# A change to a kernel

A Trainium2 kernel in raw Bass. Each change is traced through the code before it is run; then its result is given, and at the end why.

## The inputs

The reference program's inputs, by name, type and shape:

~~~text
r_dense: float32 [2048, 13]
r_sparse_idx: int32 [2048, 26]
L0_rec_emb_tables: float32 [26, 12500, 64]
L0_rec_dw1: float32 [13, 64]
L0_rec_db1: float32 [64]
L0_rec_dw2: float32 [64, 64]
L0_rec_db2: float32 [64]
L0_rec_ow1: float32 [2079, 512]
L0_rec_ob1: float32 [512]
L0_rec_ow2: float32 [512, 256]
L0_rec_ob2: float32 [256]
L0_rec_ow3: float32 [256, 128]
L0_rec_ob3: float32 [128]
L0_rec_ow4: float32 [128, 1]
L0_rec_ob4: float32 [1]
~~~

## The kernel

This version passes the check below.

~~~python
from contextlib import ExitStack
import numpy as np
import concourse.bass as bass
from concourse import mybir
F32 = mybir.dt.float32
I32 = mybir.dt.int32
U32 = mybir.dt.uint32
ALU = mybir.AluOpType
ACT = mybir.ActivationFunctionType
P = 128
TILES = 2
GROUPS = [(0, 4), (4, 8), (8, 12), (12, 13)]
def kernel_body(
    nc: bass.Bass,
    dense_t: bass.AP,
    idx: bass.AP,
    row_base: bass.AP,
    table: bass.AP,
    dw1: bass.AP,
    dw2: bass.AP,
    ow1: bass.AP,
    ow1_pairs: bass.AP,
    ow2: bass.AP,
    ow3: bass.AP,
    ow4: bass.AP,
    biases: bass.AP,
    ident: bass.AP,
    out: bass.AP,
    V: int,
):
    ND, B = dense_t.shape
    D = dw1.shape[1]
    H1, H2, H3 = ow1.shape[1], ow2.shape[1], ow3.shape[1]
    N = TILES * P
    MACROS = B // N
    NF = idx.shape[2] // TILES
    NP = NF // 2
    SLOTS = NF + 1
    NDELTA = (SLOTS - 1) // 2
    QUAD = 32
    PC = 3
    PR = SLOTS // PC * NDELTA
    M1, M2 = H1 // P, H2 // P
    CHUNK = 512
    COLS = TILES * NF
    assert SLOTS % PC == 0 and PR <= P and 2 * D == P and H3 == P and GROUPS[-1][1] == NP
    with ExitStack() as ctx:
        def sb(name, shape, dt=F32):
            return ctx.enter_context(nc.sbuf_tensor(name, shape, dt))
        def psum(name, shape):
            return ctx.enter_context(nc.psum_tensor(name, shape, F32))
        def sem(name):
            return ctx.enter_context(nc.semaphore(name))
        tr_ps = psum("tr_ps", [P, 2, CHUNK])
        l1_ps = psum("l1_ps", [P, 2, CHUNK])
        gram_ps = psum("gram_ps", [P, 2 * TILES, CHUNK])
        idx_raw = sb("idx_raw", [P, MACROS, COLS], I32)
        base_sb = sb("base_sb", [P, COLS], I32)
        wrap = sb("wrap", [P, MACROS, COLS])
        idx_f = sb("idx_f", [P, MACROS, COLS])
        all_rows = sb("all_rows", [P, (MACROS + 1) * COLS], U32)
        rows = sb("rows", [P, TILES, NF], U32)
        emb = sb("emb", [P, TILES, NP, 2 * D])
        feat = sb("feat", [P, QUAD, N])
        gram_b = sb("gram_b", [P, TILES, SLOTS + NDELTA, QUAD])
        pairs_b = sb("pairs_b", [P, TILES, SLOTS, NDELTA])
        pairs = sb("pairs", [PR, PC, N])
        dense_sb = sb("dense_sb", [ND, B])
        dense_h = sb("dense_h", [D, B])
        dense_e = sb("dense_e", [D, B])
        dw1_sb = sb("dw1_sb", [ND, D])
        dw2_sb = sb("dw2_sb", [D, D])
        w1_sb = sb("w1_sb", [P, NP, H1])
        w1d_sb = sb("w1d_sb", [D, H1])
        w1p_sb = sb("w1p_sb", [PR, PC, H1])
        w2_sb = sb("w2_sb", [P, M1, H2])
        w3_sb = sb("w3_sb", [P, M2, H3])
        w4_sb = sb("w4_sb", [P, 1])
        bias_sb = sb("bias_sb", [P, 10])
        ident_sb = sb("ident_sb", [P, P])
        h1 = sb("h1", [P, M1, N])
        h2 = sb("h2", [P, M2, N])
        h3 = sb("h3", [P, N])
        y = sb("y", [1, B])
        OB1, OB2, OB3 = 0, M1, M1 + M2
        DB1, DB2, OB4 = OB3 + 1, OB3 + 2, OB3 + 3
        idx_in = sem("idx_in")
        gather_turn = sem("gather_turn")
        gram_turn = sem("gram_turn")
        dense_w_in = sem("dense_w_in")
        ident_in = sem("ident_in")
        w1_in = [sem(f"w1_in{n}") for n in range(len(GROUPS))]
        w1x_in = sem("w1x_in")
        w234_in = sem("w234_in")
        gathered = [[sem(f"gathered{t}_{n}") for n in range(NP)] for t in range(TILES)]
        out_stored = sem("out_stored")
        idx_step = sem("idx_step")
        rows_done = sem("rows_done")
        rows_in = sem("rows_in")
        zeros_in = sem("zeros_in")
        gram_turned = sem("gram_turned")
        dve_evac = sem("dve_evac")
        h1_dve = sem("h1_dve")
        h2_dve = sem("h2_dve")
        h3_ready = sem("h3_ready")
        dense_h_ready = sem("dense_h_ready")
        dense_e_ready = sem("dense_e_ready")
        dense_in = sem("dense_in")
        act_evac = sem("act_evac")
        gram_ext = sem("gram_ext")
        pairs_picked = sem("pairs_picked")
        h1_act = sem("h1_act")
        h2_act = sem("h2_act")
        y_ready = sem("y_ready")
        dense1_done = sem("dense1_done")
        dense2_done = sem("dense2_done")
        transposed = sem("transposed")
        gram_done = sem("gram_done")
        pairs_done = sem("pairs_done")
        l1_done = sem("l1_done")
        l2_done = sem("l2_done")
        l3_done = sem("l3_done")
        l4_done = sem("l4_done")
        TR_A, TR_B = [1, 2, 3, 4], [5, 6, 7, 8]
        EV_A, EV_B = [1, 1, 2, 2], [3, 3, 5, 4]
        EV_PAIRS = [4, 5]
        TR_N, EV_N = 8, 5
        w1_dram = ow1[D:D + NP * P, :].rearrange("(k p) n -> p k n", p=P)
        block = ctx.enter_context(nc.Block())
        @block.sync
        def _(sp):
            sp.dma_start(idx_raw[:], idx).then_inc(idx_in, 16)
            sp.dma_start(base_sb[:], row_base).then_inc(idx_in, 16)
            sp.dma_start(ident_sb[:], ident).then_inc(ident_in, 16)
            for n, (a, b) in enumerate(GROUPS):
                sp.dma_start(w1_sb[:, a:b, :], w1_dram[:, a:b, :]).then_inc(w1_in[n], 16)
            sp.dma_start(w1d_sb[:], ow1[0:D, :]).then_inc(w1x_in, 16)
            sp.dma_start(w1p_sb[:], ow1_pairs.rearrange("(c r) n -> r c n", r=PR)).then_inc(w1x_in, 16)
            sp.dma_start(w2_sb[:], ow2.rearrange("(k p) n -> p k n", p=P)).then_inc(w234_in, 16)
            sp.dma_start(w3_sb[:], ow3.rearrange("(k p) n -> p k n", p=P)).then_inc(w234_in, 16)
            sp.dma_start(w4_sb[:], ow4).then_inc(w234_in, 16)
            sp.wait_ge(y_ready, MACROS)
            sp.dma_start(out.rearrange("b o -> o b"), y[:]).then_inc(out_stored, 16)
            sp.wait_ge(out_stored, 16)
        @block.gpsimd
        def _(pool):
            def gather(t):
                for k in range(NP):
                    for e in range(2):
                        c = 2 * k + e
                        pool.indirect_dma_start(
                            out=emb[:, t, k, e * D:(e + 1) * D], out_offset=None, in_=table,
                            in_offset=bass.IndirectOffsetOnAxis(ap=rows[:, t, c:c + 1], axis=0),
                        ).then_inc(gathered[t][k], 16)
            with pool.Fori(0, MACROS) as m:
                for t in range(TILES):
                    pool.wait_ge(rows_in, m * TILES + t + 1)
                    pool.sem_inc(gather_turn, 1)
                    gather(t)
        @block.vector
        def _(dve):
            def next_rows(m, t):
                nc.vector.tensor_copy(rows[:, t, :], all_rows[:, bass.ds(m * COLS + t * NF, NF)]).then_inc(rows_in, 1)
            dve.wait_ge(idx_in, 32)
            step = 0
            for a, b in ((0, 1), (1, MACROS)):
                r, w, f = idx_raw[:, a:b, :], wrap[:, a:b, :], idx_f[:, a:b, :]
                base = base_sb[:].rearrange("p (o c) -> p o c", o=1).to_broadcast([P, b - a, COLS])
                nc.vector.tensor_scalar(w, r, 0.0, float(V), ALU.is_lt, ALU.mult).then_inc(idx_step, 1)
                dve.wait_ge(idx_step, step + 1)
                nc.vector.tensor_tensor(f, r, w, ALU.add).then_inc(idx_step, 1)
                dve.wait_ge(idx_step, step + 2)
                nc.vector.tensor_scalar(w, f, 0.0, float(V - 1), ALU.max, ALU.min).then_inc(idx_step, 1)
                dve.wait_ge(idx_step, step + 3)
                nc.vector.tensor_tensor(all_rows[:, a * COLS:b * COLS].rearrange("p (m c) -> p m c", c=COLS),
                                        w, base, ALU.add).then_inc(rows_done, 1)
                step += 3
                if a == 0:
                    dve.wait_ge(rows_done, 1)
                    for t in range(TILES):
                        next_rows(0, t)
            nc.vector.memset(all_rows[:, MACROS * COLS:], 0).then_inc(rows_done, 1)
            nc.vector.memset(feat[0:D, SLOTS:QUAD, :], 0.0).then_inc(zeros_in, 1)
            def evac_features(m, t, n):
                a, b = GROUPS[n]
                cols = slice(t * P, (t + 1) * P)
                src = tr_ps[:, n % 2, 0:(b - a) * P].rearrange("p (k c) -> p k c", c=P)
                dve.wait_ge(transposed, m * TR_N + (TR_A, TR_B)[t][n])
                nc.vector.tensor_copy(feat[:, a:b, cols], src)
                nc.vector.tensor_copy(feat[0:D, NP + a:NP + b, cols], src[D:P]).then_inc(dve_evac, 1)
            def turn_gram(m, t):
                dve.wait_ge(gram_done, m * TILES + t + 1)
                src = gram_ps[:, 2 * t:2 * t + 2, :].rearrange("p k (j g) -> p g (k j)", g=QUAD)[:, 0:SLOTS, :]
                nc.vector.transpose(gram_b[:, t, 0:SLOTS, :], src).then_inc(gram_turned, 1)
            def small_layers(m):
                dve.wait_ge(l2_done, (m + 1) * M2)
                nc.vector.tensor_scalar(h2[:, 1, :], gram_ps[:, 1, 0:N], bias_sb[:, OB2 + 1:OB2 + 2], 0.0,
                                        ALU.add, ALU.max).then_inc(h2_dve, 1)
                dve.wait_ge(l3_done, m + 1)
                nc.vector.tensor_scalar(h3[:], gram_ps[:, 2, 0:N], bias_sb[:, OB3:OB3 + 1], 0.0,
                                        ALU.add, ALU.max).then_inc(h3_ready, 1)
            def body(m, before):
                evac_features(m, 0, 1)
                if before is not None:
                    small_layers(before)
                evac_features(m, 0, 3)
                next_rows(m + 1, 0)
                turn_gram(m, 0)
                evac_features(m, 1, 1)
                evac_features(m, 1, 3)
                next_rows(m + 1, 1)
                turn_gram(m, 1)
                dve.wait_ge(pairs_done, m * TILES + 2)
                nc.vector.tensor_copy(pairs[:, :, P:2 * P],
                                      tr_ps[0:PR, 1, 0:PC * P].rearrange("p (c b) -> p c b", b=P)).then_inc(dve_evac, 1)
                dve.wait_ge(l1_done, m * 2 + 2)
                for j in (2, 3):
                    last = nc.vector.tensor_scalar(h1[:, j, :], l1_ps[:, 1, (j - 2) * N:(j - 1) * N],
                                                   bias_sb[:, OB1 + j:OB1 + j + 1], 0.0, ALU.add, ALU.max)
                last.then_inc(h1_dve, 1)
            dve.wait_ge(dense_w_in, 4 * 16)
            dve.wait_ge(rows_done, 3)
            body(0, None)
            with dve.Fori(1, MACROS) as m:
                body(m, m - 1)
            small_layers(MACROS - 1)
        @block.scalar
        def _(act):
            act.dma_start(bias_sb[:], biases).then_inc(dense_w_in, 16)
            act.dma_start(dense_sb[:], dense_t).then_inc(dense_w_in, 16)
            act.dma_start(dw1_sb[:], dw1).then_inc(dense_w_in, 16)
            act.dma_start(dw2_sb[:], dw2).then_inc(dense_w_in, 16)
            act.wait_ge(dense_w_in, 4 * 16)
            for c in range(B // CHUNK):
                cols = slice(c * CHUNK, (c + 1) * CHUNK)
                act.wait_ge(dense1_done, c + 1)
                nc.scalar.activation(dense_h[:, cols], gram_ps[0:D, c, :], ACT.Relu,
                                     bias=bias_sb[0:D, DB1:DB1 + 1]).then_inc(dense_h_ready, 1)
            for c in range(B // CHUNK):
                cols = slice(c * CHUNK, (c + 1) * CHUNK)
                act.wait_ge(dense2_done, c + 1)
                nc.scalar.activation(dense_e[:, cols], gram_ps[0:D, c, :], ACT.Relu,
                                     bias=bias_sb[0:D, DB2:DB2 + 1]).then_inc(dense_e_ready, 1)
            act.wait_ge(dense_e_ready, B // CHUNK)
            def evac_features(m, t, n):
                a, b = GROUPS[n]
                cols = slice(t * P, (t + 1) * P)
                src = tr_ps[:, n % 2, 0:(b - a) * P].rearrange("p (k c) -> p k c", c=P)
                act.wait_ge(transposed, m * TR_N + (TR_A, TR_B)[t][n])
                nc.scalar.copy(feat[:, a:b, cols], src)
                nc.scalar.copy(feat[0:D, NP + a:NP + b, cols], src[D:P]).then_inc(act_evac, 1)
            def pick_pairs(m, t):
                act.wait_ge(gram_turned, m * TILES + t + 1)
                nc.scalar.copy(gram_b[:, t, SLOTS:SLOTS + NDELTA, SLOTS - NDELTA:SLOTS],
                               gram_b[:, t, 0:NDELTA, SLOTS - NDELTA:SLOTS]).then_inc(gram_ext, 1)
                act.wait_ge(gram_ext, m * TILES + t + 1)
                flat = gram_b[:, t, :, :].rearrange("p g f -> p (g f)")
                src = bass.AP(tensor=flat.tensor, offset=flat.offset + QUAD,
                              ap=[flat.ap[0], [QUAD + 1, SLOTS], [QUAD, NDELTA]])
                nc.scalar.copy(pairs_b[:, t, :, :], src).then_inc(pairs_picked, 1)
            def hidden2(m):
                act.wait_ge(l2_done, m * M2 + 1)
                nc.scalar.activation(h2[:, 0, :], gram_ps[:, 0, 0:N], ACT.Relu,
                                     bias=bias_sb[:, OB2:OB2 + 1]).then_inc(h2_act, 1)
            def result(m):
                act.wait_ge(l4_done, m + 1)
                nc.scalar.activation(y[0:1, bass.ds(m * N, N)], gram_ps[0:1, 3, 0:N], ACT.Identity,
                                     bias=bias_sb[0:1, OB4:OB4 + 1]).then_inc(y_ready, 1)
            def body(m, before):
                evac_features(m, 0, 0)
                nc.scalar.copy(feat[0:D, NF, :], dense_e[:, bass.ds(m * N, N)]).then_inc(dense_in, 1)
                if before is not None:
                    hidden2(before)
                evac_features(m, 0, 2)
                if before is not None:
                    result(before)
                pick_pairs(m, 0)
                evac_features(m, 1, 0)
                act.wait_ge(pairs_done, m * TILES + 1)
                nc.scalar.copy(pairs[:, :, 0:P],
                               tr_ps[0:PR, 0, 0:PC * P].rearrange("p (c b) -> p c b", b=P)).then_inc(act_evac, 1)
                evac_features(m, 1, 2)
                pick_pairs(m, 1)
                act.wait_ge(l1_done, m * 2 + 1)
                for j in (0, 1):
                    last = nc.scalar.activation(h1[:, j, :], l1_ps[:, 0, j * N:(j + 1) * N], ACT.Relu,
                                                bias=bias_sb[:, OB1 + j:OB1 + j + 1])
                last.then_inc(h1_act, 1)
            body(0, None)
            with act.Fori(1, MACROS) as m:
                body(m, m - 1)
            hidden2(MACROS - 1)
            result(MACROS - 1)
        @block.tensor
        def _(pe):
            pe.wait_ge(dense_w_in, 4 * 16)
            for c in range(B // CHUNK):
                nc.tensor.matmul(gram_ps[0:D, c, :], dw1_sb[:], dense_sb[:, c * CHUNK:(c + 1) * CHUNK],
                                 start=True, stop=True).then_inc(dense1_done, 1)
            for c in range(B // CHUNK):
                pe.wait_ge(dense_h_ready, c + 1)
                nc.tensor.matmul(gram_ps[0:D, c, :], dw2_sb[:], dense_h[:, c * CHUNK:(c + 1) * CHUNK],
                                 start=True, stop=True).then_inc(dense2_done, 1)
            pe.wait_ge(ident_in, 16)
            def transposes(m, t, n):
                evac = (act_evac, dve_evac)[n % 2]
                before = {(0, 0): 0, (0, 1): 0, (0, 2): EV_A[0], (0, 3): EV_A[1],
                          (1, 0): EV_A[2], (1, 1): EV_A[3], (1, 2): EV_PAIRS[0], (1, 3): EV_B[1]}[t, n]
                pe.wait_ge(evac, m * EV_N + before)
                a, b = GROUPS[n]
                for k in range(a, b):
                    pe.wait_ge(gathered[t][k], m * 32 + 32)
                    last = nc.tensor.transpose(tr_ps[:, n % 2, (k - a) * P:(k - a + 1) * P], emb[:, t, k, :],
                                               ident_sb[:])
                last.then_inc(transposed, 1)
            def layer1(w, x, first=False, last=False):
                for j in range(M1):
                    mm = nc.tensor.matmul(l1_ps[:, j // 2, (j % 2) * N:(j % 2 + 1) * N], w[:, j * P:(j + 1) * P], x,
                                          start=first and j % 2 == 0, stop=last, skip_group_check=True)
                    if last and j % 2 == 1:
                        mm.then_inc(l1_done, 1)
            def features1(m, a, b):
                for n, (ga, gb) in enumerate(GROUPS):
                    if max(a, ga) < min(b, gb):
                        pe.wait_ge((act_evac, dve_evac)[n % 2], m * EV_N + EV_B[n])
                    for k in range(max(a, ga), min(b, gb)):
                        layer1(w1_sb[:, k, :], feat[:, k, :])
            def gram(m, t):
                pe.sem_inc(gram_turn, 1)
                for j in range(QUAD):
                    for q in range(P // QUAD):
                        s = t * P + q * QUAD + j
                        c = j % 16 * QUAD
                        mm = nc.tensor.matmul(gram_ps[q * QUAD:(q + 1) * QUAD, 2 * t + j // 16, c:c + SLOTS],
                                              feat[0:D, :, s], feat[0:D, 0:SLOTS, s], start=True, stop=True)
                mm.then_inc(gram_done, 1)
            def turn_pairs(m, t):
                pe.wait_ge(pairs_picked, m * TILES + t + 1)
                pe.wait_ge((act_evac, dve_evac)[t], m * EV_N + EV_PAIRS[t] - 1)
                flat = pairs_b[:, t, :, :].rearrange("p f d -> p (f d)")
                for c in range(PC):
                    mm = nc.tensor.transpose(tr_ps[0:PR, t, c * P:(c + 1) * P], flat[:, c * PR:(c + 1) * PR],
                                             ident_sb[:])
                mm.then_inc(pairs_done, 1)
            def layer2(m):
                pe.wait_ge(h1_act, m + 1)
                pe.wait_ge(h1_dve, m + 1)
                for j in range(M2):
                    for k in range(M1):
                        mm = nc.tensor.matmul(gram_ps[:, j, 0:N], w2_sb[:, k, j * P:(j + 1) * P], h1[:, k, :],
                                              start=(k == 0), stop=(k == M1 - 1))
                    mm.then_inc(l2_done, 1)
            def layer3(m):
                pe.wait_ge(h2_act, m + 1)
                pe.wait_ge(h2_dve, m + 1)
                for k in range(M2):
                    mm = nc.tensor.matmul(gram_ps[:, 2, 0:N], w3_sb[:, k, :], h2[:, k, :],
                                          start=(k == 0), stop=(k == M2 - 1))
                mm.then_inc(l3_done, 1)
            def layer4(m):
                pe.wait_ge(h3_ready, m + 1)
                nc.tensor.matmul(gram_ps[0:1, 3, 0:N], w4_sb[:], h3[:], start=True, stop=True).then_inc(l4_done, 1)
            def body(m, before):
                transposes(m, 0, 0)
                transposes(m, 0, 1)
                if before is not None:
                    layer2(before)
                transposes(m, 0, 2)
                transposes(m, 0, 3)
                if before is not None:
                    layer3(before)
                pe.wait_ge(dense_in, m + 1)
                pe.wait_ge(act_evac, m * EV_N + EV_A[2])
                pe.wait_ge(dve_evac, m * EV_N + EV_A[3])
                gram(m, 0)
                if before is not None:
                    layer4(before)
                transposes(m, 1, 0)
                transposes(m, 1, 1)
                pe.wait_ge(h1_act, m)
                pe.wait_ge(h1_dve, m)
                layer1(w1d_sb[:], feat[0:D, NF, :], first=True)
                features1(m, 0, 4)
                turn_pairs(m, 0)
                features1(m, 4, 7)
                transposes(m, 1, 2)
                features1(m, 7, 10)
                transposes(m, 1, 3)
                features1(m, 10, 11)
                if before is not None:
                    pe.wait_ge(y_ready, m)
                pe.wait_ge(dve_evac, m * EV_N + EV_B[3])
                gram(m, 1)
                features1(m, 11, 12)
                turn_pairs(m, 1)
                features1(m, 12, 13)
                pe.wait_ge(dve_evac, m * EV_N + EV_PAIRS[1])
                for c in range(PC):
                    layer1(w1p_sb[:, c, :], pairs[:, c, :], last=(c == PC - 1))
            pe.wait_ge(zeros_in, 1)
            for s in w1_in:
                pe.wait_ge(s, 16)
            pe.wait_ge(w1x_in, 32)
            pe.wait_ge(w234_in, 48)
            body(0, None)
            with pe.Fori(1, MACROS) as m:
                body(m, m - 1)
            layer2(MACROS - 1)
            layer3(MACROS - 1)
            layer4(MACROS - 1)
def pair_rows(slots, deltas, emb_of_slot):
    n = len(emb_of_slot)
    number = {}
    for f in range(n):
        for g in range(f + 1, n):
            number[f, g] = len(number)
    order = []
    for s in range(slots):
        for d in range(1, deltas + 1):
            f, g = emb_of_slot[s], emb_of_slot[(s + d) % slots]
            order.append(number[min(f, g), max(f, g)])
    return order
def kernel(**inputs):
    import numpy as _np
    import concourse.bacc as _bacc
    from concourse import mybir as _mybir
    from concourse.bass_utils import run_bass_kernel_spmd as _run
    x = {k.removeprefix("L0_rec_"): _np.asarray(v) for k, v in inputs.items()}
    NF, V, D = x["emb_tables"].shape
    B = x["r_dense"].shape[0]
    NP, SLOTS = NF // 2, NF + 1
    macros = B // (TILES * P)
    idx = x["r_sparse_idx"].reshape(macros, TILES, P, NF).transpose(2, 0, 1, 3).reshape(P, macros, TILES * NF)
    emb_of_slot = [2 * k + 1 for k in range(NP)] + [2 * k + 2 for k in range(NP)] + [0]
    ow1_pairs = x["ow1"][SLOTS * D:][_np.array(pair_rows(SLOTS, NF // 2, emb_of_slot))]
    biases = _np.zeros((P, 10), _np.float32)
    biases[:, 0:4] = x["ob1"].reshape(4, P).T
    biases[:, 4:6] = x["ob2"].reshape(2, P).T
    biases[:, 6] = x["ob3"]
    biases[0:D, 7] = x["db1"]
    biases[0:D, 8] = x["db2"]
    biases[0, 9] = x["ob4"][0]
    row_base = _np.tile(_np.arange(NF, dtype=_np.int32) * V, (P, TILES))
    arrays = {
        "dense_t_dram": x["r_dense"].T,
        "idx_dram": idx,
        "row_base_dram": row_base,
        "table_dram": x["emb_tables"].reshape(NF * V, D),
        "dw1_dram": x["dw1"],
        "dw2_dram": x["dw2"],
        "ow1_dram": x["ow1"],
        "ow1_pairs_dram": ow1_pairs,
        "ow2_dram": x["ow2"],
        "ow3_dram": x["ow3"],
        "ow4_dram": x["ow4"],
        "biases_dram": biases,
        "ident_dram": _np.eye(P, dtype=_np.float32),
    }
    arrays = {k: _np.ascontiguousarray(v) for k, v in arrays.items()}
    nc = _bacc.Bacc("TRN2", target_bir_lowering=False, num_devices=1)
    args = [nc.dram_tensor(k, a.shape, _mybir.dt.from_np(a.dtype), kind="ExternalInput").ap()
            for k, a in arrays.items()]
    args.append(nc.dram_tensor("out_dram", (B, 1), F32, kind="ExternalOutput").ap())
    kernel_body(nc, *args, V)
    r = _run(nc, [arrays], core_ids=[0])
    return r.results[0]["out_dram"]
~~~

## The check

Each version is built for the chip and then run in the instruction-level simulator with its race detector on. The run must end, and the outputs must be finite and agree with the reference within bounds. A version can fail by a data race, a semaphore race, a deadlock, NaN or inf, wrong values, a read of memory that it has not written, or a refusal by the build. The simulator fills memory that was never written with NaN and refuses most reads of bytes that still belong to an earlier tile. The race detector takes semaphore waits and drains, with what follows from them, as order. Queue order serves between TensorE's matmuls and transposes, except in the row-tile case below; on another engine it does not order a compute instruction's write after an earlier compute instruction's read, whatever the distance. It also counts as data races, when nothing orders them, two engines on one PSUM bank and 32-partition quadrant, reads included; two matmuls from different row tiles of one tiling mode into one bank and quadrant; and two Pool instructions in which different Q7 cores both read or both write the same 16 partitions, the cores being counted from each operand's start partition. A wait on an engine's compute instruction covers its earlier compute instructions. Most reads of SBUF or PSUM bytes last written under another tensor's name are refused, padding included.

## Change 1, to the kernel above

~~~diff
--- before.py
+++ after.py
@@ -9,6 +9,7 @@
 ACT = mybir.ActivationFunctionType
 P = 128
 TILES = 2
+GRAM_PARTS = 8
 GROUPS = [(0, 4), (4, 8), (8, 12), (12, 13)]
 def kernel_body(
     nc: bass.Bass,
@@ -54,6 +55,7 @@
         tr_ps = psum("tr_ps", [P, 2, CHUNK])
         l1_ps = psum("l1_ps", [P, 2, CHUNK])
         gram_ps = psum("gram_ps", [P, 2 * TILES, CHUNK])
+        SMALL = 2
         idx_raw = sb("idx_raw", [P, MACROS, COLS], I32)
         base_sb = sb("base_sb", [P, COLS], I32)
         wrap = sb("wrap", [P, MACROS, COLS])
@@ -194,17 +196,17 @@
                 nc.vector.transpose(gram_b[:, t, 0:SLOTS, :], src).then_inc(gram_turned, 1)
             def small_layers(m):
                 dve.wait_ge(l2_done, (m + 1) * M2)
-                nc.vector.tensor_scalar(h2[:, 1, :], gram_ps[:, 1, 0:N], bias_sb[:, OB2 + 1:OB2 + 2], 0.0,
+                nc.vector.tensor_scalar(h2[:, 1, :], gram_ps[:, SMALL + 1, 0:N], bias_sb[:, OB2 + 1:OB2 + 2], 0.0,
                                         ALU.add, ALU.max).then_inc(h2_dve, 1)
                 dve.wait_ge(l3_done, m + 1)
-                nc.vector.tensor_scalar(h3[:], gram_ps[:, 2, 0:N], bias_sb[:, OB3:OB3 + 1], 0.0,
+                nc.vector.tensor_scalar(h3[:], gram_ps[:, SMALL, 0:N], bias_sb[:, OB3:OB3 + 1], 0.0,
                                         ALU.add, ALU.max).then_inc(h3_ready, 1)
             def body(m, before):
                 evac_features(m, 0, 1)
-                if before is not None:
-                    small_layers(before)
                 evac_features(m, 0, 3)
                 next_rows(m + 1, 0)
+                if before is not None:
+                    small_layers(before)
                 turn_gram(m, 0)
                 evac_features(m, 1, 1)
                 evac_features(m, 1, 3)
@@ -260,11 +262,11 @@
                 nc.scalar.copy(pairs_b[:, t, :, :], src).then_inc(pairs_picked, 1)
             def hidden2(m):
                 act.wait_ge(l2_done, m * M2 + 1)
-                nc.scalar.activation(h2[:, 0, :], gram_ps[:, 0, 0:N], ACT.Relu,
+                nc.scalar.activation(h2[:, 0, :], gram_ps[:, SMALL, 0:N], ACT.Relu,
                                      bias=bias_sb[:, OB2:OB2 + 1]).then_inc(h2_act, 1)
             def result(m):
                 act.wait_ge(l4_done, m + 1)
-                nc.scalar.activation(y[0:1, bass.ds(m * N, N)], gram_ps[0:1, 3, 0:N], ACT.Identity,
+                nc.scalar.activation(y[0:1, bass.ds(m * N, N)], gram_ps[0:1, SMALL + 1, 0:N], ACT.Identity,
                                      bias=bias_sb[0:1, OB4:OB4 + 1]).then_inc(y_ready, 1)
             def body(m, before):
                 evac_features(m, 0, 0)
@@ -313,8 +315,8 @@
                     last = nc.tensor.transpose(tr_ps[:, n % 2, (k - a) * P:(k - a + 1) * P], emb[:, t, k, :],
                                                ident_sb[:])
                 last.then_inc(transposed, 1)
-            def layer1(w, x, first=False, last=False):
-                for j in range(M1):
+            def layer1(w, x, first=False, last=False, outs=range(M1)):
+                for j in outs:
                     mm = nc.tensor.matmul(l1_ps[:, j // 2, (j % 2) * N:(j % 2 + 1) * N], w[:, j * P:(j + 1) * P], x,
                                           start=first and j % 2 == 0, stop=last, skip_group_check=True)
                     if last and j % 2 == 1:
@@ -325,15 +327,18 @@
                         pe.wait_ge((act_evac, dve_evac)[n % 2], m * EV_N + EV_B[n])
                     for k in range(max(a, ga), min(b, gb)):
                         layer1(w1_sb[:, k, :], feat[:, k, :])
-            def gram(m, t):
+            def gram_begins():
                 pe.sem_inc(gram_turn, 1)
-                for j in range(QUAD):
+            def gram(t, part):
+                n = QUAD // GRAM_PARTS
+                for j in range(part * n, (part + 1) * n):
                     for q in range(P // QUAD):
                         s = t * P + q * QUAD + j
                         c = j % 16 * QUAD
                         mm = nc.tensor.matmul(gram_ps[q * QUAD:(q + 1) * QUAD, 2 * t + j // 16, c:c + SLOTS],
                                               feat[0:D, :, s], feat[0:D, 0:SLOTS, s], start=True, stop=True)
-                mm.then_inc(gram_done, 1)
+                if part == GRAM_PARTS - 1:
+                    mm.then_inc(gram_done, 1)
             def turn_pairs(m, t):
                 pe.wait_ge(pairs_picked, m * TILES + t + 1)
                 pe.wait_ge((act_evac, dve_evac)[t], m * EV_N + EV_PAIRS[t] - 1)
@@ -342,55 +347,69 @@
                     mm = nc.tensor.transpose(tr_ps[0:PR, t, c * P:(c + 1) * P], flat[:, c * PR:(c + 1) * PR],
                                              ident_sb[:])
                 mm.then_inc(pairs_done, 1)
-            def layer2(m):
-                pe.wait_ge(h1_act, m + 1)
-                pe.wait_ge(h1_dve, m + 1)
-                for j in range(M2):
-                    for k in range(M1):
-                        mm = nc.tensor.matmul(gram_ps[:, j, 0:N], w2_sb[:, k, j * P:(j + 1) * P], h1[:, k, :],
-                                              start=(k == 0), stop=(k == M1 - 1))
-                    mm.then_inc(l2_done, 1)
+            def layer2(m, j):
+                if j == 0:
+                    pe.wait_ge(h1_act, m + 1)
+                    pe.wait_ge(h1_dve, m + 1)
+                for k in range(M1):
+                    mm = nc.tensor.matmul(gram_ps[:, SMALL + j, 0:N], w2_sb[:, k, j * P:(j + 1) * P], h1[:, k, :],
+                                          start=(k == 0), stop=(k == M1 - 1))
+                mm.then_inc(l2_done, 1)
             def layer3(m):
                 pe.wait_ge(h2_act, m + 1)
                 pe.wait_ge(h2_dve, m + 1)
                 for k in range(M2):
-                    mm = nc.tensor.matmul(gram_ps[:, 2, 0:N], w3_sb[:, k, :], h2[:, k, :],
+                    mm = nc.tensor.matmul(gram_ps[:, SMALL, 0:N], w3_sb[:, k, :], h2[:, k, :],
                                           start=(k == 0), stop=(k == M2 - 1))
                 mm.then_inc(l3_done, 1)
             def layer4(m):
                 pe.wait_ge(h3_ready, m + 1)
-                nc.tensor.matmul(gram_ps[0:1, 3, 0:N], w4_sb[:], h3[:], start=True, stop=True).then_inc(l4_done, 1)
+                nc.tensor.matmul(gram_ps[0:1, SMALL + 1, 0:N], w4_sb[:], h3[:], start=True, stop=True).then_inc(l4_done, 1)
             def body(m, before):
                 transposes(m, 0, 0)
                 transposes(m, 0, 1)
                 if before is not None:
-                    layer2(before)
+                    layer2(before, 0)
                 transposes(m, 0, 2)
                 transposes(m, 0, 3)
                 if before is not None:
-                    layer3(before)
+                    layer2(before, 1)
                 pe.wait_ge(dense_in, m + 1)
                 pe.wait_ge(act_evac, m * EV_N + EV_A[2])
                 pe.wait_ge(dve_evac, m * EV_N + EV_A[3])
-                gram(m, 0)
+                gram_begins()
+                gram(0, 0)
+                gram(0, 1)
+                if before is not None:
+                    layer3(before)
+                gram(0, 2)
+                gram(0, 3)
                 if before is not None:
                     layer4(before)
-                transposes(m, 1, 0)
-                transposes(m, 1, 1)
+                gram(0, 4)
+                gram(0, 5)
                 pe.wait_ge(h1_act, m)
                 pe.wait_ge(h1_dve, m)
                 layer1(w1d_sb[:], feat[0:D, NF, :], first=True)
+                gram(0, 6)
+                gram(0, 7)
+                transposes(m, 1, 0)
+                transposes(m, 1, 1)
                 features1(m, 0, 4)
                 turn_pairs(m, 0)
                 features1(m, 4, 7)
                 transposes(m, 1, 2)
-                features1(m, 7, 10)
+                features1(m, 7, 9)
                 transposes(m, 1, 3)
-                features1(m, 10, 11)
+                features1(m, 9, 10)
                 if before is not None:
                     pe.wait_ge(y_ready, m)
                 pe.wait_ge(dve_evac, m * EV_N + EV_B[3])
-                gram(m, 1)
+                gram_begins()
+                for n in range(GRAM_PARTS):
+                    gram(1, n)
+                    if n < M1:
+                        layer1(w1_sb[:, 10, :], feat[:, 10, :], outs=[n])
                 features1(m, 11, 12)
                 turn_pairs(m, 1)
                 features1(m, 12, 13)
@@ -405,7 +424,8 @@
             body(0, None)
             with pe.Fori(1, MACROS) as m:
                 body(m, m - 1)
-            layer2(MACROS - 1)
+            layer2(MACROS - 1, 0)
+            layer2(MACROS - 1, 1)
             layer3(MACROS - 1)
             layer4(MACROS - 1)
 def pair_rows(slots, deltas, emb_of_slot):
~~~

### Trace

1. The diff, in order.
 - `GRAM_PARTS = 8` and `SMALL = 2` are constants; no new memory.
 - DVE `small_layers` reads gram_ps banks 3 and 2 (was 1 and 2). It moves behind `evac_features(m, 0, 3)` and `next_rows(m + 1, 0)`.
 - ACT `hidden2` reads bank 2 (was 0); `result` still reads bank 3.
 - `layer1` gains `outs`.
 - `gram` is cut into parts; only the last increments gram_done. The gram_turn increment becomes `gram_begins`.
 - `layer2` takes j and writes bank 2+j; `layer3` writes bank 2, `layer4` bank 3.
 - PE `body` interleaves gram(0) with layers 3 and 4 and the dense layer1, delays transposes(1,0) and (1,1), and spreads feature 10 over gram(1). The tail calls layer2 twice.

2. Gram coverage. n = 32/8 = 4. Part 0 gives j=0..3, part 3 gives 12..15, part 7 gives 28..31. With `2 * t + j // 16`, parts 0-3 of t=0 write bank 0 and parts 4-7 bank 1; t=1 writes banks 2 and 3. All 32 j occur once, so `turn_gram` finds each of its columns c..c+26 written. gram_done rises once per t: 2m+1, 2m+2, as DVE expects.

3. Can layer2(before, 0) in body 1 overwrite bank 2 while DVE still reads turn_gram(0, 1)? At the end of body 0 PE runs turn_pairs(0, 1), which waits `pairs_picked` >= 2. ACT raises that after waiting gram_turned >= 2, which the DVE transpose raises. Both banks 2 and 3 are free. The chain repeats at the last m and before the tail layer2.

4. Sharing of banks 2 and 3 by the small layers, body m=1.
 - layer2 j=0 writes bank 2, l2_done=1; ACT waits `m * M2 + 1` = 1 and reads bank 2 while PE may write bank 3 with j=1. The banks differ.
 - l2_done=2; DVE waits (0+1)*2 = 2 and reads bank 3. ACT is at most on bank 2.
 - layer3 overwrites bank 2 after `h2_act` >= 1, raised by bank 2's reader, and `h2_dve` >= 1.
 - DVE reads bank 2 after l3_done >= 1. layer4 writes bank 3 after h3_ready >= 1, and its former reader was covered by h2_dve.
 - ACT reads bank 3 after l4_done >= 1.
 A middle trip shifts every count by one set. Each accumulation group is contiguous: no other matmul enters bank 2 or 3 between its k=0 and last k. That matters because, by the Trainium skill's PSUM page, a first_mm clears the bits of its whole bank in the written quadrants.

5. Does gram(0) now collide with anyone? During layer3 and layer4, gram parts touch only banks 0 and 1. Their earlier reader, turn_gram(m-1, 0), is covered by turn_pairs(m-1, 0). At m=0 the dense readers on ACT precede the copy that raises dense_in, and PE waits `dense_in` >= 1. That also clears banks 2 and 3 for gram(1) of m=0.

6. gram(1) writes banks 2 and 3. Last readers are DVE h3 on bank 2, covered by layer4's h3_ready, and ACT result on bank 3, covered by `pe.wait_ge(y_ready, m)`. Both waits stay ahead of `gram_begins()`. Closed for m=1 and beyond; body 0 has no such readers.

7. Could the new order deadlock? Trip m=1:
 - PE transposes (0,0),(0,1); layer2 j=0 needs h1 counts 1, from the end of body 0.
 - ACT evac(0,0) makes act_evac 6, then dense_in, hidden2, evac(0,2) after transposes(0,2), act_evac 7.
 - DVE evac(0,1), evac(0,3), making dve_evac 7; neither needs small_layers.
 - PE layer2 j=1, then its waits act 7, dve 7 are met; gram parts 0,1; layer3 needs h2 from both, which are queued with met waits.
 - DVE h3, PE layer4, ACT result, PE parts 4-7, gram_done.
 - DVE turn_gram(1,0), ACT pick_pairs, while PE does transposes (1,0),(1,1). ACT evac(1,0) gives 8; turn_pairs(0) needs 5+4-1=8.
 No step waits on something queued behind it. The tail has l2, h2, l3, h3, l4 in the same chain.

8. Evacuation counts. DVE order is still (0,1)=1, (0,3)=2, (1,1)=3, (1,3)=4, pairs=5; ACT is 1, 2, 3, pairs 4, (1,2)=5. Delayed transposes(1,0) wait 2 and (1,1) wait 2. transposed still reaches 5 and 6 in that order. turn_pairs and the later transposes keep their places relative to them.

9. `next_rows(m + 1, 0)` before small_layers: may it overwrite rows still read by a gather, or release a gather onto emb still read? evac_features(m, 0, 3) waits `transposed` >= 8m+4; PE reached that after every gathered[0][k] >= 32m+32 and after its reads of emb t=0. The wait precedes next_rows in DVE's order, so both are ordered. It does not depend on the small layers.

10. layer1. The dense piece is issued before transposes(1,0); it reads `feat[0:D, NF, :]`, all 256 columns, written by the one ACT copy behind dense_in. It starts both l1 banks; j=1 and j=3 find cleared bits and overwrite. The h1_act/h1_dve waits stay directly before it, so the old l1 readers are done. Is any k lost or doubled? 0-3, 4-6, 7-8, 9, then 10 with outs 0..3, then 11, 12: thirteen, each over four outputs. None of the outs has start or last, and gram uses other banks.

11. Feature 10 needs the group (8,12) at both tiles. features1(m, 7, 9) includes k=8 and waits act_evac 5m+5, which is ACT's evac(1,2). It follows transposes(1,2), and ACT's pairs copy before it needs turn_pairs(m, 0), already issued. transposes(1,3) waits dve 5m+3, reached by evac(1,1). gram(1) needs dve 5m+4 and has that wait; its even groups are covered by act 5m+5.

12. Overwrites of SBUF operands. h1 is rewritten after l1_done, and PE's layer2(before, 1) precedes that in PE order, which completes in order per the skill's tensor engine page. h2 is rewritten after a later l2_done, behind the earlier layer3; h3 after l3_done, behind the earlier layer4. feat columns 128:256 are rewritten on transposed 8m+5 or later, behind all readers of the former trip; gram(m, 0) reads only columns 0:128, and the dense layer1 slot is not in that evacuation.

13. Row tiles: gram and w1d operands start at partition 0, as do the 128-row ones, so no two different row tiles meet in a bank. Operand shapes and dtypes are unchanged. gram_turn is raised but nothing waits on it.

14. No fault was met. The riskiest new access is layer2's j=0 write to bank 2 just after turn_gram read it; `pe.wait_ge(pairs_picked, m * TILES + t + 1)` in turn_pairs closes it, and layer3's reuse of bank 2 is closed by h2_act. The forecast is a run that ends with correct values.

Verdict before the run: it passes the check (chance of passing: 94 in 100).

### Result

The version passed the check.

## Why change 1 passed

A near version deadlocked:

~~~text
DeadlockException: Deadlock detected!
simulate(): machine quiescent with 6 timeline(s) still parked — deadlock:
  Core 0: PE waits for DVE, DVE waits for PE.
  The program has branches, so an instruction said to be still to come may never run.
  Core 0: PE is stuck at I-975 (EventSemaphore, just before kernel.py:338): dve_evac (Sem143) is 6 and must be >= 7. DVE I-300 (TensorCopy, kernel.py:192) adds 1 on each pass of its loop, and DVE is stuck in that loop at I-306; 4 more instructions would add to it.
[cut]
~~~

From that version to this one:

~~~diff
--- before.py
+++ after.py
@@ -204,8 +204,8 @@
             def body(m, before):
                 evac_features(m, 0, 1)
-                if before is not None:
-                    small_layers(before)
                 evac_features(m, 0, 3)
                 next_rows(m + 1, 0)
+                if before is not None:
+                    small_layers(before)
                 turn_gram(m, 0)
                 evac_features(m, 1, 1)
~~~

The easiest place to break is the pairing of PE's moved `layer3` with DVE's order. In `body`, `layer3(before)` now follows `gram(0, 1)`, behind `pe.wait_ge(dve_evac, m * EV_N + EV_A[3])`. `small_layers` waits `l3_done`, which only `layer3` raises, so DVE must do `evac_features(m, 0, 3)` first. The changed order, with `small_layers(before)` after `next_rows(m + 1, 0)`, does that.

The near version kept `small_layers` ahead of that evacuation. At m=1 PE needs 5 + 2 = 7 on `dve_evac`; body 0 gave 5 and `evac_features(1, 0, 1)` made 6. The message shows exactly 6 against 7. Both `layer2` halves are issued before that PE wait, so `l2_done` can reach 2. DVE therefore likely stood at the `l3_done` wait; the message does not name the semaphore at I-306. The four remaining adders match `evac_features` (0,3), (1,1), (1,3) and the pairs copy.

In the earlier passing kernel the same DVE order was safe because `layer3(before)` came ahead of PE's `dve_evac` wait. The deciding rule comes from the code: an engine's queued wait must not need an increment placed behind another engine's wait for something queued behind that first wait. Reuse of banks 2 and 3 by the small layers and `gram(1)` also holds: `pairs_picked`, `h2_act`, `h2_dve`, `h3_ready` and `y_ready` order each reader of their results before the next writer.

On a chip. No chip run of this version is shown, and a pass in the simulator leaves that open.

The trace in hindsight. The forecast was right. Step 7 decided it: it ran m=1, took `dve_evac` to 7 and noted that neither evacuation needs `small_layers`, which is the exact cycle the near version fell into. Steps 3 to 6 close the reuse of banks 2 and 3, and steps 8 and 11 recount correctly against `EV_A`, `EV_B` and `EV_PAIRS`. The pass agrees with the deadlock and bank doubts that the trace closed; no step rested on left-out lines.

To carry over. When a producer on one engine is moved behind a wait on another engine, check that the other engine issues the awaited increment before it waits for that producer, using the counts of the first trip in which both exist.
